# A change to a kernel

A Trainium2 kernel in raw Bass. Each change is traced through the code before it is run; then its result is given, and at the end why.

## The inputs

The reference program's inputs, by name, type and shape:

~~~text
L0_attn_x: float32 [4, 512, 256]
L0_attn_W_K: float32 [16, 128, 256]
L0_attn_W_Q: float32 [16, 128, 256]
L0_attn_W_V: float32 [16, 128, 256]
L0_attn_W_O: float32 [256, 2048]
L0_ffn_down_w: float32 [256, 128]
L0_ffn_down_b: float32 [128]
L0_ffn_up_w: float32 [128, 256]
L0_ffn_up_b: float32 [256]
L0_ffn_router_w: float32 [256, 8]
L0_ffn_router_b: float32 [8]
L0_ffn_shared_w1: float32 [128, 128]
L0_ffn_shared_b1: float32 [128]
L0_ffn_shared_w2: float32 [128, 128]
L0_ffn_shared_b2: float32 [128]
L0_ffn_core_w: float32 [256, 256]
L0_ffn_core_b: float32 [256]
L0_ffn_e0_w1: float32 [128, 128]
L0_ffn_e0_b1: float32 [128]
L0_ffn_e0_w2: float32 [128, 128]
L0_ffn_e0_b2: float32 [128]
L0_ffn_e1_w1: float32 [128, 256]
L0_ffn_e1_b1: float32 [256]
L0_ffn_e1_w2: float32 [256, 128]
L0_ffn_e1_b2: float32 [128]
L0_ffn_e2_w1: float32 [128, 384]
L0_ffn_e2_b1: float32 [384]
L0_ffn_e2_w2: float32 [384, 128]
L0_ffn_e2_b2: float32 [128]
L0_ffn_e3_w1: float32 [128, 512]
L0_ffn_e3_b1: float32 [512]
L0_ffn_e3_w2: float32 [512, 128]
L0_ffn_e3_b2: float32 [128]
L0_ffn_e4_w1: float32 [128, 128]
L0_ffn_e4_b1: float32 [128]
L0_ffn_e4_w2: float32 [128, 128]
L0_ffn_e4_b2: float32 [128]
L0_ffn_e5_w1: float32 [128, 256]
L0_ffn_e5_b1: float32 [256]
L0_ffn_e5_w2: float32 [256, 128]
L0_ffn_e5_b2: float32 [128]
L0_ffn_e6_w1: float32 [128, 384]
L0_ffn_e6_b1: float32 [384]
L0_ffn_e6_w2: float32 [384, 128]
L0_ffn_e6_b2: float32 [128]
L0_ffn_e7_w1: float32 [128, 512]
L0_ffn_e7_b1: float32 [512]
L0_ffn_e7_w2: float32 [512, 128]
L0_ffn_e7_b2: float32 [128]
L0_c: float32 [4, 256]
L0_wmod: float32 [256, 1536]
~~~

## The kernel

This version passes the check below. Parts that the changes do not touch are left out, as marked.

~~~python
from contextlib import ExitStack
import concourse.bass as bass
from concourse import mybir
F32 = mybir.dt.float32
F32R = mybir.dt.float32r
U32 = mybir.dt.uint32
ALU = mybir.AluOpType
ACT = mybir.ActivationFunctionType
AX = mybir.AxisListType
B, S, D, H, DH = 4, 512, 256, 16, 128
NU = B * H
NG = 4
HID = [128, 256, 384, 512, 128, 256, 384, 512]
NC = sum(HID) // 128
EXPERT = [e for e, h in enumerate(HID) for _ in range(h // 128)]
LAG = 3
EULER = 2.718281828459045
WARM = 56, 4, 18
INV = 1.0 / float(DH) ** 0.5
BIG = 3.0e38
F_W1, F_DOWN, F_CORE, F_SH1, F_SH2, F_UP, F_RT = 0, 2560, 2816, 3328, 3456, 3584, 3840
F_END = 3856
W2_END = NC * 128
C_ID, C_MASK, C_EXM, C_IOTA, C_COST, C_RB, C_ONE, C_END = 0, 128, 640, 800, 808, 816, 824, 832
B_DOWN, B_SH1, B_B1, B_SH2, B_END = 0, 1, 2, 22, 23
P_OFF = [0, 128, 384, 768]
S_AT = [(1, 0), (2, 256), (1, 128), (0, 0)]
S_ORDER = [(1, [0, 2]), (0, [3]), (2, [1])]
T_OFF = [0, 512, 1024, 896]
T_AT = [0, 0, 0, 384]
T_COLS = {0: (0, 512), 1: (512, 1024), 2: (1024, 1280)}
T_ORDER = [(2, [2]), (1, [1, 3]), (0, [0])]
def unit(u):
    return u // 16, (u % 16) // 4, u % 4
def attention_plan():
    pre, post = {}, {}
    fill = {}
    def put(where, i, *events):
        where.setdefault(i, []).extend(events)
    put(post, 0, ("mg",))
    put(post, 1, ("ms",))
    for b in (1, 2, 3):
        i = (0, 3, 6)[b - 1]
        fill[i] = [[("st", b, 0)], [("st", b, 1)], [("st", b, 2)], [("st", b, 3)]]
        fill[i + 1] = [[("nm", b, 0)], [("nm", b, 1)]]
        put(post, i + 1, ("h", b, 0))
        put(post, i + 1 + (b > 1), ("h", b, 1))
    for n in range(4, 16):
        put(pre, 16 * (n // 4 - 1) + 5 + 2 * (n % 4), ("wh", n))
    for n in range(16, 20):
        put(pre, 34 + n, ("wh", n))
    fill[20] = [[("d0", 0)], [("d0", 1)], [], [], [("d0", 2)]]
# ... lines 53 to 58 left out
    fill[58] = [[("rs", 0, 1), ("rs", 0, 2)]] + fill[58]
    put(post, 58, *[("rp", 0, c) for c in range(4)])
    fill[59] += [[], [("rs", 0, 3)], [("rs", 0, 4)]]
    fill[60] = [[("rs", 0, k)] for k in range(5, 10)]
    fill[61] = [[("rs", 0, k)] for k in range(10, 15)]
    put(post, 61, ("wt", 0))
    fill[62] = [[("st", 6, 0), ("st", 6, 1)], [("st", 6, 2)], [("st", 6, 3)], [("nm", 6, 0), ("nm", 6, 1)]]
    put(post, 61, ("wh", 20))
    plan = [("b1",), ("mod0",)] + [("st", 0, k) for k in range(4)] + [("silu",), ("wh", 0), ("wh", 1),
            ("nm", 0, 0), ("nm", 0, 1), ("mod",),
            ("h", 0, 0), ("h", 0, 1), ("wh", 2), ("q", 0), ("k", 0), ("v", 0, 0), ("S", 0), ("norm", 0), ("q", 1), ("k", 1), ("v", 0, 1), ("T", 0), ("wh", 3)]
    for i in range(NU):
        steps = list(fill.get(i, []))
        def add(*events):
            for ev in events:
                plan.append(ev)
                if steps and ev[0] in ("S", "q", "wo", "z", "v", "T"):
                    plan.extend(steps.pop(0))
        if i + 1 < NU:
            add(("S", i + 1))
        if i + 2 < NU:
            add(("q", i + 2), ("k", i + 2))
        if i + 1 < NU:
            add(("norm", i + 1))
        if i >= 2:
            add(("wo", i // 2 - 1, i % 2))
        add(*pre.get(i, []))
        add(("z", i))
        if i + 2 < NU:
            add(("v", i // 2 + 1, i % 2))
        if i + 1 < NU:
            add(("T", i + 1))
        plan += [ev for group in steps for ev in group]
        plan += post.get(i, [])
        if i + 2 == NU:
# ... lines 94 to 98 left out
    def put(t, j, *events):
        at.setdefault((t, j), []).extend(events)
# ... lines 101 to 121 left out
        def at_(i, *events):
            put(*divmod(i, NC + 1), *events)
# ... lines 124 to 142 left out
    chunks = B * (NC + 1)
# ... lines 144 to 159 left out
def EXP_OF(n):
    t, j = divmod(n, NC + 1)
    return t, (0 if j == 0 else 1 + EXPERT[j - 1])
MISC = {"h": True, "q": True, "k": True, "v": True, "z": True, "wo": False, "h2": True, "r": False,
        "dn": True, "up": False, "wt": False, "D": False, "mg": False, "ms": False, "dt": False}
BY_V = (0, 21, 22)
OWN = [("acc", B - 1, 8)]
def build(nc, x, ct, wmod, wat, wfa, wfb, cst, bcol, b2, ub, cb, out, scr, scw):
    plan = attention_plan() + ffn_plan()
    use, rd = {}, {}
    for ev in plan:
        if ev[0] in MISC:
# ... lines 172 to 182 left out
    for ev in plan:
        if ev[0] in ("h", "h2"):
            wo_before[ev] = sum(1 for w in plan[:plan.index(ev)] if w[0] == "wo")
    with ExitStack() as ctx:
        def sb(name, cols, dt=F32, parts=128):
            return ctx.enter_context(nc.sbuf_tensor(name, [parts, cols], dt))
        def sem(name):
            return ctx.enter_context(nc.semaphore(name))
        hh, hl = sb("hh", 4096, F32R), sb("hl", 4096, F32R)
        W = [sb("W0", 8192, F32R), sb("W1", 8192, F32R)]
        X = sb("X", 4096)
        tmp = sb("tmp", 1024)
        fb = sb("fb", 1024)
        stage = sb("stage", 2048)
        cc = sb("cc", C_END)
        gab = sb("gab", 2048)
        bc = sb("bc", B_END)
        rows = sb("rows", 128 + 1024, parts=8)
        oub = sb("oub", 256)
# ... lines 202 to 207 left out
        ri = sb("ri", 4)
# ... lines 209 to 216 left out
        with ExitStack() as att:
            def sa(name, cols, dt=F32):
                return att.enter_context(nc.sbuf_tensor(name, [128, cols], dt))
            vh, vl = sa("vh", 2048, F32R), sa("vl", 2048, F32R)
            qk = sa("qk", 2048, F32R)
            zt = sa("zt", 4096, F32R)
            pth, ptl = sa("pth", 1280, F32R), sa("ptl", 1280, F32R)
            PB = sa("PB", 1280)
        Gr = sb("Gr", 4096, F32R)
        ur = sb("ur", 2048, F32R)
        gxh, gxl = sb("gxh", 2048, F32R), sb("gxl", 2048, F32R)
        oh, ol = sb("oh", 512, F32R), sb("ol", 512, F32R)
        prod = sb("prod", 1024)
        gob = sb("gob", 256)
        PS = [ctx.enter_context(nc.psum_tensor(f"S{n}", [128, 512], F32)) for n in range(3)]
        PT = [ctx.enter_context(nc.psum_tensor(f"T{n}", [128, 512], F32)) for n in range(2)] + [PS[2]]
        M = [ctx.enter_context(nc.psum_tensor(f"M{n}", [128, 512], F32)) for n in range(3)]
        ident = cc[:, C_ID:C_ID + 128]
        mask = cc[:, C_MASK:C_MASK + 512]
        s_x = [sem(f"s_x{b}") for b in range(B)]
        s_ct, s_wm, s_wm2, s_c, s_b, s_bc, s_g = (sem(n) for n in ("s_ct", "s_wm", "s_wm2", "s_c", "s_b", "s_bc", "s_g"))
        s_st = [sem("s_st0"), sem("s_st1")]
        s_wh, s_wl, s_wd = sem("s_wh"), sem("s_wl"), sem("s_wd")
        s_sil, s_mod, s_mc, s_gr, s_gd = (sem(n) for n in ("s_sil", "s_mod", "s_mc", "s_gr", "s_gd"))
        mf, mh, me = sem("mf"), sem("mh"), sem("me")
        s_S, s_M, s_E, s_N, s_T = (sem(n) for n in ("s_S", "s_M", "s_E", "s_N", "s_T"))
        s_ph, s_pl = sem("s_ph"), sem("s_pl")
        s_v, s_a, s_mh = sem("s_v"), sem("s_a"), sem("s_mh")
        s_ve, s_r0, s_xn = sem("s_ve"), sem("s_r0"), sem("s_xn")
# ... lines 246 to 252 left out
        s_ri, s_P3, s_rt, s_st_ = sem("s_ri"), sem("s_P3"), sem("s_rt"), sem("s_st_")
# ... lines 254 to 257 left out
        s_fin, s_out = sem("s_fin"), sem("s_out")
        def bank(ev):
            return M[use[ev] % 3]
        def hT(b, k):
            s = slice(b * 1024 + k * 512, b * 1024 + k * 512 + 512)
            return hh[:, s], hl[:, s]
        def hTc(b, k, c):
            s = slice(b * 1024 + k * 512 + c * 128, b * 1024 + k * 512 + c * 128 + 128)
            return hh[:, s], hl[:, s]
        def wt(slot, at, n):
            return W[slot][:, at:at + n], W[slot][:, 4096 + at:4096 + at + n]
        def zs(h):
            return zt[:, h * 1024:h * 1024 + 512], zt[:, h * 1024 + 512:h * 1024 + 1024]
        def u_at(t):
            o = (t % 2) * 1024
            return ur[:, o:o + 512], ur[:, o + 512:o + 1024]
        def gx_at(t, k):
            o = (t % 2) * 1024 + k * 512
            return gxh[:, o:o + 512], gxl[:, o:o + 512]
        def acc_at(t):
            return stage[:, 1024 + (t % 2) * 512:1536 + (t % 2) * 512]
        def Gs(n):
            o = (n % 4) * 1024
            return Gr[:, o:o + 512], Gr[:, o + 512:o + 1024]
        def wb_at(i):
            o = (i % 2) * 512
            return (gab if i % 4 < 2 else tmp)[:, o:o + 512]
        def wT(t):
            return rows[0:8, 128 + (t % 2) * 512:640 + (t % 2) * 512]
        def xn_at(ev):
            return stage[:, 0:1024] if ev[:2] == ("h2", 3) else tmp[:]
        def lane(pair, a, n):
            return pair[0][:, a:a + n], pair[1][:, a:a + n]
        def piece(n):
            if n < 16:
                return wat[n // 4][:, (n % 4) * 1024:(n % 4) * 1024 + 1024], (n // 4) % 2, (n % 4) * 1024, 1024
            if n < 20:
                a = (n - 16) * 1024
                w = min(1024, F_END - a)
                return wfa[:, a:a + w], 0, a, w
            a = (n - 20) * 1024
            w = min(1024, W2_END - a)
            return wfb[:, a:a + w], 1, a, w
        def piece_after(n):
            if n < 8:
                return None
            if n < 20:
                return ("wo", 8 * (n // 4) - 9, 1)
            return ("v", NU // 2 - 1, 1)
        block = ctx.enter_context(nc.Block())
        @block.sync
        def _(sp):
            def load(n):
                src, _, _, w = piece(n)
                sp.dma_start(stage[:, (n % 2) * 1024:(n % 2) * 1024 + w], src).then_inc(s_st[n % 2], 16)
            def load_x(b):
                sp.dma_start(X[:, b * 1024:b * 1024 + 1024], x[:, b * 1024:b * 1024 + 1024]).then_inc(s_x[b], 16)
# ... lines 315 to 319 left out
            for ev in plan:
                if ev[0] == "ms":
                    sp.wait_ge(mf, use[ev] + 1)
                    load_x(2)
                    load_x(3)
                elif ev[0] == "wh":
                    n = ev[1]
                    if n == 2:
                        sp.dma_start(X[:, 2048:4096], wmod[:, 1024:3072]).then_inc(s_wm2, 16)
                        load_x(1)
                    if n + 2 < 23:
                        sp.wait_ge(s_wl, n) if n else sp.wait_ge(s_wd, 1)
                        load(n + 2)
                elif ev[0] == "wt":
                    t = ev[1]
                    sp.wait_ge(me, use[ev] + 1)
                    sp.dma_start(scw[8 * t:8 * t + 8, :], wT(t)).then_inc(s_ws[t], 16)
                elif ev[0] == "wl":
                    i = ev[1]
                    sp.wait_ge(s_ws[i // 8], 16)
                    if i < 2:
                        sp.wait_ge(me, use[("wo", NU // 2 - 1, 1)] + 1)
                    elif i < 4:
                        sp.wait_ge(mf, use[("h2", 2, 1)] + 1)
                    else:
                        sp.wait_ge(s_ac, acc_no[divmod(i - 4, 8)[0], (i - 4) % 8 + 1] + 1)
                    sp.dma_start(wb_at(i), scw[i:i + 1, :].broadcast_to([128, 512])).then_inc(s_wb[i % 4], 16)
                elif ev[0] == "up" and (ev[2] == 1 or ev[1] == B - 1):
                    _, t, c = ev
                    sp.wait_ge(s_fin, 2 * t + c + 1)
                    s = slice(t * 1024 + 512 * c * (t == B - 1), t * 1024 + 512 * (c + 1))
                    sp.dma_start(out[:, s], X[:, s]).then_inc(s_out, 16)
            sp.wait_ge(s_out, 16 * (B + 1))
        @block.gpsimd
        def _(pool):
            pool.memset(rs[:, 12:16], -0.5).then_inc(s_mh, 1)
            pool.memset(ebase[:], float(EULER)).then_inc(s_mh, 1)
            pool.dma_start(bc[:], bcol).then_inc(s_bc, 16)
            pool.dma_start(rows[:, 0:128], b2).then_inc(s_b, 16)
            pool.dma_start(oub[:], ub.broadcast_to([128, 256])).then_inc(s_b, 16)
            pool.dma_start(gab[:, 0:256], cb.broadcast_to([128, 256])).then_inc(s_b, 16)
            ln_no = 0
            for ev in plan:
# ... lines 363 to 368 left out
                if ev[0] == "mg":
                    rg, g1, g2 = rows[0:4, 640:1152], gab[0:4, 0:512], gab[0:4, 512:1024]
                    pool.wait_ge(s_ob, 2)
                    pool.wait_ge(me, use[ev] + 1)
                    pool.tensor_scalar(g2, rg, 0.0, 2.0, ALU.is_ge, ALU.mult).then_inc(s_gr, 1)
                    pool.wait_ge(s_gr, 1)
                    pool.tensor_scalar(g2, g2, -1.0, None, ALU.add).then_inc(s_gr, 1)
                    pool.wait_ge(s_gr, 2)
                    pool.tensor_tensor(g1, rg, g2, ALU.mult).then_inc(s_gr, 1)
                    pool.wait_ge(s_gr, 3)
                    pool.tensor_scalar(g1, g1, 0.25, None, ALU.max).then_inc(s_gr, 1)
                    pool.wait_ge(s_gr, 4)
                    pool.tensor_tensor(rg, g1, g2, ALU.mult).then_inc(s_gr, 1)
                    pool.wait_ge(s_gr, 5)
                    for n in range(2):
                        pool.dma_start(scr[n], rows[0:4, 640 + 256 * n:896 + 256 * n]).then_inc(s_gd, 16)
                    pool.wait_ge(s_gd, 32)
                    flat = scr.rearrange("(o a) b n -> o (a b n)", o=1)
                    pool.dma_start(gab[:], flat.broadcast_to([128, 2048])).then_inc(s_g, 16)
                if ev[0] == "acc" and ev[2] > 0 and ev not in OWN:
                    _, t, e = ev
                    i = 8 * t + e - 1
                    pool.wait_ge(s_ac, acc_no[(t, e)] + 1)
                    pool.wait_ge(s_pa, i) if i else None
                    pool.tensor_tensor(acc_at(t), acc_at(t), prod[:, (i % 2) * 512:(i % 2) * 512 + 512],
                                       ALU.add).then_inc(s_pa, 1)
                if ev[0] == "rp" or (ev[0] == "rs" and ev[2] == 9):
                    pool.wait_ge(s_rt, 15 * ev[1] + (3 if ev[0] == "rp" else 10))
                    if ev[0] == "rp":
                        w, dst, src = 8, rt[:, 64 + 8 * ev[2]:72 + 8 * ev[2]], rt[:, 32 + 8 * ev[2]:40 + 8 * ev[2]]
                    else:
                        w, dst, src = 4, rt[:, 168:172], rt[:, 160:164]
                    pool.tensor_tensor(dst, ebase[:, 0:w], src, ALU.pow).then_inc(s_le, 1)
                if ev[0] == "wh" and ev[1] not in BY_V:
                    n = ev[1]
# ... lines 404 to 406 left out
                    pool.tensor_tensor(lo, stage[:, (n % 2) * 1024:(n % 2) * 1024 + w], hi.bitcast(F32),
                                       ALU.subtract).then_inc(s_wl, 1)
                if ev[0] == "wo":
                    _, p, c2 = ev
                    a = unit(2 * p)[1] * 1024 + c2 * 512
                    pool.wait_ge(me, use[ev] + 1)
                    if p:
                        pool.wait_ge(s_y, 2 * p + c2 - 1)
                    pool.tensor_tensor(X[:, a:a + 512], X[:, a:a + 512], fb[:, c2 * 512:c2 * 512 + 512],
                                       ALU.add).then_inc(s_y, 1)
                if ev[0] == "hs":
                    _, t, k = ev
                    pool.wait_ge(me, use[("h2", t, 1)] + 1)
                    pool.wait_ge(mf, use[("h2", 3, 1)] + 1)
# ... lines 421 to 423 left out
                if ev[0] == "xb":
                    t = ev[1]
                    g = gab[:, 1024 + t * 256:1280 + t * 256]
                    if t:
                        pool.wait_ge(s_xb, 2 * t)
                    pool.wait_ge(s_xn, 2 * (B + t) + 2)
                    pool.wait_ge(s_g, 16)
                    pool.tensor_tensor(gob[:], oub[:], g, ALU.mult).then_inc(s_xb, 1)
                    pool.wait_ge(s_xb, 2 * t + 1)
                    y = X[:, t * 1024:t * 1024 + 1024].rearrange("p (a n) -> p a n", a=4)
                    gg = gob[:].rearrange("p (a n) -> p a n", a=1)
                    pool.tensor_tensor(y, y, gg.broadcast_to([128, 4, 256]), ALU.add).then_inc(s_xb, 1)
                if ev[0] == "up" and ev[1] < B - 1:
                    _, t, c = ev
# ... lines 438 to 442 left out
        def _(act):
            act.dma_start(sil[:, 0:8], ct).then_inc(s_ct, 16)
            act.dma_start(PB[:, 0:1024], wmod[:, 0:1024]).then_inc(s_wm, 16)
            def exps(u, ns):
                for n in ns:
                    bk, chunks = S_ORDER[n]
                    act.wait_ge(s_M, 3 * u + n + 1)
                    if u > 0 and n == 0:
                        act.wait_ge(s_N, u)
                    for i in chunks:
                        w = 128 * (i + 1)
                        a = S_AT[i][1]
                        ins = act.activation(PB[:, P_OFF[i]:P_OFF[i] + w], PS[bk][:, a:a + w], ACT.Exp,
                                             bias=nb[:, i:i + 1], scale=-1.0, accum_out=sm[:, i:i + 1])
                    ins.then_inc(s_E, 1)
            for ev in plan:
                kind = ev[0]
                if kind == "mod0":
                    act.wait_ge(s_ct, 16)
                    act.activation(sil[:, 8:16], sil[:, 0:8], ACT.Exp, scale=-1.0).then_inc(s_sil, 1)
                elif kind == "b1":
                    act.wait_ge(s_bc, 16)
                    act.activation(g0[:, 0:20], bc[:, B_B1:B_B1 + 20], ACT.Gelu).then_inc(s_g0, 1)
                elif kind == "wh":
# ... lines 467 to 469 left out
                    if piece_after(n):
                        act.wait_ge(mf, use[piece_after(n)] + 1)
                    act.copy(wt(slot, a, w)[0], stage[:, (n % 2) * 1024:(n % 2) * 1024 + w]).then_inc(s_wh, 1)
                elif kind in ("h", "h2"):
                    _, b, k = ev
# ... lines 475 to 480 left out
                    scale = modt[:, o + 8 + 4 * k + b:o + 9 + 4 * k + b]
                    act.activation(hT(b, k)[0], bank(ev)[:], ACT.Identity, bias=bias, scale=scale).then_inc(mh, 1)
                    act.activation(bank(ev)[:], bank(ev)[:], ACT.Identity, bias=bias, scale=scale).then_inc(s_v, 1)
                elif kind == "norm":
                    u = ev[1]
                    act.wait_ge(s_ri, u + 1)
                    p = PB[:, P_OFF[3]:P_OFF[3] + 512]
                    act.activation(p, p, ACT.Copy, scale=ri[:, 3:4]).then_inc(s_P3, 1)
                elif kind in ("q", "k", "v", "z"):
                    act.wait_ge(mf, use[ev] + 1)
# ... lines 491 to 495 left out
                        o = (ev[1] % 2) * 1024 + ev[2] * 512
                        dst = vh[:, o:o + 512]
                    else:
                        dst = zs(ev[1] % 4)[0]
                    act.copy(dst, bank(ev)[:]).then_inc(mh, 1)
                    if kind == "q" and ev[1] >= 2:
                        exps(ev[1] - 1, [1, 2])
                elif kind == "S":
                    u = ev[1]
                    exps(u, [0] if 1 <= u < NU - 1 else [0, 1, 2])
                elif kind == "T":
                    u = ev[1]
                    for n, (bk, _) in enumerate(T_ORDER):
                        a, z = T_COLS[bk]
                        act.wait_ge(s_T, 3 * u + n + 1)
                        act.copy(pth[:, a:z], PT[bk][:, 0:z - a]).then_inc(s_ph, 1)
                elif kind == "dn":
                    t = ev[1]
                    act.wait_ge(mf, use[ev] + 1)
                    if t == 0:
                        act.wait_ge(s_T, 3 * NU)
                    else:
                        act.wait_ge(me, use[("dn", t - 1)] + 1)
                    act.activation(u_at(t)[0], bank(ev)[:], ACT.Gelu,
                                   bias=bc[:, B_DOWN:B_DOWN + 1]).then_inc(mh, 1)
                    act.activation(bank(ev)[:], bank(ev)[:], ACT.Gelu,
                                   bias=bc[:, B_DOWN:B_DOWN + 1]).then_inc(s_v, 1)
# ... lines 523 to 530 left out
                elif kind == "w1":
# ... lines 532 to 534 left out
                    act.wait_ge(s_f1, n + 1)
                    act.activation(Gs(n)[0], PS[n % 3][:], ACT.Gelu, bias=bias).then_inc(s_gh, 1)
                    act.activation(PS[n % 3][:], PS[n % 3][:], ACT.Gelu, bias=bias).then_inc(s_v, 1)
        @block.tensor
        def _(pe):
            def mm3(o, lhs, rhs, start, stop, **kw):
                pe.matmul(o, lhs[0], rhs[0], start=start, stop=False, **kw)
                pe.matmul(o, lhs[0], rhs[1], start=False, stop=False, **kw)
                return pe.matmul(o, lhs[1], rhs[0], start=False, stop=stop, **kw)
            pe.wait_ge(s_z, 1)
            def warm(n):
                for _ in range(n):
                    pe.matmul(PT[0][:, 0:128], Dz[:], Dz[:], start=True, stop=True)
            warm(WARM[0])
            ln_no = 0
            for ev in plan:
# ... lines 551 to 592 left out
                elif kind in ("q", "k"):
                    g, b, h = unit(ev[1])
                    if h == 0:
                        pe.wait_ge(me, use[("h", b, 0)] + 1)
                        pc = 4 * g + (kind == "k")
                        pe.wait_ge(s_wl, pc) if pc else pe.wait_ge(s_wd, 1)
                    a = (kind == "k") * 1024 + h * 128
                    for k in range(2):
# ... lines 601 to 613 left out
                elif kind == "S":
# ... lines 615 to 620 left out
                    for n, (bk, chunks) in enumerate(S_ORDER):
                        if u > 0:
                            pe.wait_ge(s_E, 3 * u - 3 + n + 1)
                            if bk == 2:
                                pe.wait_ge(s_pl, 3 * u - 2)
                        for i in chunks:
                            a, w = S_AT[i][1], 128 * (i + 1)
                            ins = mm3(PS[bk][:, a:a + w], lane(q, 128 * i, 128), lane(kk, 0, w), True, True)
                        ins.then_inc(s_S, 1)
                elif kind == "T":
                    u = ev[1]
                    pe.wait_ge(s_N, u + 1)
                    pe.wait_ge(s_P3, u + 1)
                    for n, (bk, chunks) in enumerate(T_ORDER):
                        if u > 0:
                            pe.wait_ge(s_pl, 3 * u - 3 + n + 1)
                        for j in chunks:
                            a = T_AT[j]
                            for i in range(j, 4):
                                ins = pe.transpose(PT[bk][:, a + 128 * (i - j):a + 128 * (i - j) + 128],
                                                   PB[:, P_OFF[i] + 128 * j:P_OFF[i] + 128 * j + 128], ident)
                        ins.then_inc(s_T, 1)
                elif kind == "z":
                    u = ev[1]
                    h = u % 4
                    pe.wait_ge(me, use[("v", u // 2, 1)] + 1)
                    va = (u // 2 % 2) * 1024 + (u % 2) * 128
                    pe.wait_ge(s_pl, 3 * u + 3)
                    for j in range(4):
                        w = 512 - 128 * j
                        ins = mm3(o[:, 128 * j:512], (vh[:, va + 256 * j:va + 256 * j + 128],
                                                      vl[:, va + 256 * j:va + 256 * j + 128]),
                                  (pth[:, T_OFF[j]:T_OFF[j] + w], ptl[:, T_OFF[j]:T_OFF[j] + w]), j == 0, j == 3)
                    ins.then_inc(mf, 1)
                elif kind == "wo":
                    _, p, c2 = ev
# ... lines 657 to 659 left out
                    for c in range(2):
                        for n in range(2):
                            h = (2 * p + n) % 4
                            ins = mm3(o[:, 256 * c:256 * c + 256], lane(zs(h), 256 * c2 + 128 * c, 128),
                                      wt(g % 2, 3072 + 256 * h, 256), n == 0, n == 1)
                    ins.then_inc(mf, 1)
                elif kind == "r":
# ... lines 667 to 684 left out
                elif kind == "w1":
# ... lines 686 to 691 left out
                    else:
                        pe.wait_ge(s_E, 3 * NU)
                    a = F_SH1 if j == 0 else F_W1 + 128 * (j - 1)
                    mm3(PS[n % 3][:], wt(0, a, 128), u_at(t), True, True).then_inc(s_f1, 1)
                elif kind == "w2":
                    n = ev[1]
                    t, j = divmod(n, NC + 1)
                    X_ = acc_no[EXP_OF(n)]
                    first, last = first_chunk[EXP_OF(n)] == n, last_chunk[EXP_OF(n)] == n
                    pe.wait_ge(s_gl, n + 1)
                    if n == 0:
                        pe.wait_ge(s_pl, 3 * NU)
                    if t == 0 and j and (j - 1) % 8 == 0:
                        (pe.wait_ge(s_wl, 20) if j == 1 else pe.wait_ge(s_wd, 1 + (j - 1) // 8))
                    if first and X_ >= 2:
                        pe.wait_ge(s_ac, X_ - 1)
# ... lines 708 to 753 left out
        def _(v):
            chain = [0]
            s_l = ctx.enter_context(nc.semaphore("s_l"))
            def link(ins):
                chain[0] += 1
                ins.then_inc(s_l, 1)
                v.wait_ge(s_l, chain[0])
            def bcast(ap, shape):
                return ap.broadcast_to(shape)
            def per(ap):
                return bcast(ap.rearrange("p (a n) -> p a n", n=1), [128, 4, 8])
# ... lines 765 to 817 left out
            def silu():
                v.wait_ge(s_ct, 16)
                v.wait_ge(s_sil, 1)
                link(v.tensor_scalar(sil[:, 16:24], sil[:, 8:16], 1.0, None, ALU.add))
                link(v.reciprocal(sil[:, 16:24], sil[:, 16:24]))
                v.tensor_tensor(sil[:, 16:24], sil[:, 16:24], sil[:, 0:8], ALU.mult).then_inc(s_sil, 1)
            tmp_read = [use[("h", b, 1)] + 1 for b in range(B)] + [use[("h2", b, 1)] + 1 for b in range(B)]
            xv = 0
            for ev in plan:
# ... lines 827 to 889 left out
                elif kind in ("h", "h2"):
                    _, b, k = ev
                    hi, lo = hT(b, k)
                    xv += 1
                    v.wait_ge(mh, rd[ev] + 1)
                    v.wait_ge(s_v, xv)
                    v.tensor_tensor(lo, bank(ev)[:], hi.bitcast(F32), ALU.subtract).then_inc(me, 1)
                elif kind in ("q", "k", "v", "z"):
                    v.wait_ge(mh, rd[ev] + 1)
                    if kind == "q":
                        hi, lo = qk[:, 0:512], qk[:, 512:1024]
# ... lines 901 to 904 left out
                        s = slice(o, o + 512)
                        hi, lo = vh[:, s], vl[:, s]
                    else:
                        hi, lo = zs(ev[1] % 4)
                    v.tensor_tensor(lo, bank(ev)[:], hi.bitcast(F32), ALU.subtract).then_inc(me, 1)
                elif kind == "S":
                    u = ev[1]
                    if u > 0:
                        v.wait_ge(s_E, 3 * u)
                    else:
                        v.wait_ge(s_c, 16)
                    for n, (bk, chunks) in enumerate(S_ORDER):
                        v.wait_ge(s_S, 3 * u + n + 1)
                        for i in chunks:
                            a, w = S_AT[i][1], 128 * (i + 1)
                            ins = v.tensor_tensor_reduce(PS[bk][:, a:a + w], PS[bk][:, a:a + w],
                                                         mask[:, 512 - w:512], -INV, BIG, ALU.add, ALU.min,
                                                         nb[:, i:i + 1])
                        ins.then_inc(s_M, 1)
                elif kind == "norm":
                    u = ev[1]
                    v.wait_ge(s_E, 3 * u + 3)
                    if u:
                        v.wait_ge(s_P3, u)
                    v.reciprocal(ri[:], sm[:]).then_inc(s_ri, 1)
                    v.wait_ge(s_ri, u + 1)
                    for i in (1, 0, 2):
                        p = PB[:, P_OFF[i]:P_OFF[i] + 128 * (i + 1)]
                        ins = v.tensor_scalar(p, p, ri[:, i:i + 1], None, ALU.mult)
                    ins.then_inc(s_N, 1)
                elif kind == "T":
                    u = ev[1]
                    for n, (bk, _) in enumerate(T_ORDER):
                        a, z = T_COLS[bk]
                        v.wait_ge(s_ph, 3 * u + n + 1)
                        v.tensor_tensor(ptl[:, a:z], PT[bk][:, 0:z - a], pth[:, a:z].bitcast(F32),
                                        ALU.subtract).then_inc(s_pl, 1)
                elif kind == "wo":
                    _, p, c2 = ev
                    b = unit(2 * p)[1]
                    v.wait_ge(mf, use[ev] + 1)
                    if p:
                        v.wait_ge(s_y, 2 * p + c2 - 1)
                    if p == 0:
                        v.wait_ge(s_g, 16)
                    ga = gab[:, b * 256:b * 256 + 256].rearrange("p (a n) -> p a n", a=1)
                    v.tensor_tensor(fb[:, c2 * 512:c2 * 512 + 512].rearrange("p (a n) -> p a n", a=2),
                                    bank(ev)[:].rearrange("p (a n) -> p a n", a=2), bcast(ga, [128, 2, 256]),
                                    ALU.mult).then_inc(me, 1)
                elif kind in ("r", "rs"):
                    b, k = ev[1], (0 if kind == "r" else ev[2])
# ... lines 956 to 958 left out
                elif kind == "d0":
# ... lines 960 to 962 left out
                    if k == 0:
                        v.wait_ge(s_g0, 1)
                        a = g0[:, 0:20].rearrange("p (a n) -> p a n", n=1)
                        ex = cc[:, C_EXM:C_EXM + 160].rearrange("p (a n) -> p a n", n=8)
                        v.tensor_tensor(gz, ex, bcast(a, [128, 20, 8]), ALU.mult).then_inc(s_d0, 1)
                    elif k == 1:
                        v.wait_ge(s_d0, 1)
# ... lines 970 to 1044 left out
                elif kind == "dn":
                    v.wait_ge(mh, rd[ev] + 1)
                    xv += 1
                    v.wait_ge(s_v, xv)
                    hi, lo = u_at(ev[1])
                    v.tensor_tensor(lo, bank(ev)[:], hi.bitcast(F32), ALU.subtract).then_inc(me, 1)
                elif kind == "gx":
                    _, t, k = ev
# ... lines 1053 to 1055 left out
                    hi, lo = gx_at(t, k)
                    v.tensor_tensor(lo, stage[:, 512:1024], hi.bitcast(F32), ALU.subtract).then_inc(s_xl, 1)
                elif kind == "w1":
                    n = ev[1]
# ... lines 1060 to 1062 left out
                    hi, lo = Gs(n)
                    v.tensor_tensor(lo, PS[n % 3][:], hi.bitcast(F32), ALU.subtract).then_inc(s_gl, 1)
                elif kind == "up":
                    _, t, c2 = ev
                    v.wait_ge(mf, use[ev] + 1)
                    if t:
                        v.wait_ge(s_fin, 2 * t - 1 + c2)
                    fbuf = fb[:, 512 * c2:512 * c2 + 512]
                    f = fbuf.rearrange("p (a n) -> p a n", a=2)
                    g = gab[:, 1024 + t * 256:1280 + t * 256].rearrange("p (a n) -> p a n", a=1)
                    v.tensor_tensor(f, bank(ev)[:].rearrange("p (a n) -> p a n", a=2), bcast(g, [128, 2, 256]),
                                    ALU.mult).then_inc(me, 1)
                    if t == B - 1:
                        v.wait_ge(me, use[ev] + 1)
# ... lines 1077 to 1079 left out
def kernel(**inputs):
# ... lines 1081 to 1083 left out
    A = {k: np.asarray(v) for k, v in inputs.items()}
    f = "L0_ffn_"
    def rowsplit(w):
        k = w.shape[0] // 128
        return w.reshape(k, 128, -1).transpose(1, 0, 2).reshape(128, -1)
    def perhead(w):
        return w.reshape(4, 4, 128, 2, 128).transpose(0, 4, 3, 1, 2).reshape(4, 128, 1024)
    wo = A["L0_attn_W_O"].reshape(256, 4, 4, 128).transpose(1, 3, 2, 0).reshape(4, 128, 1024)
# ... lines 1092 to 1111 left out
    ins = {
        "x": rowsplit(A["L0_attn_x"].reshape(2048, 256)),
        "ct": rowsplit(np.ascontiguousarray(A["L0_c"].T)),
        "wmod": np.concatenate([rowsplit(wm[:, 0:512]), rowsplit(wm[:, 512:])], 1),
        "wat": wat, "wfa": wfa, "wfb": wfb, "cst": cst, "bcol": bcol, "b2": b2,
        "ub": A[f + "up_b"][None], "cb": A[f + "core_b"][None],
# ... lines 1118 to 1120 left out
    for name, a in ins.items():
        arrays["in_" + name] = np.ascontiguousarray(a)
        aps[name] = nc.dram_tensor("in_" + name, a.shape, F32, kind="ExternalInput").ap()
    out = nc.dram_tensor("out_0", (128, 4096), F32, kind="ExternalOutput").ap()
    scr = nc.dram_tensor("scr", (2, 4, 256), F32, kind="Internal").ap()
    scw = nc.dram_tensor("scw", (8 * B, 512), F32, kind="Internal").ap()
# ... lines 1127 to 1131 left out
~~~

## The check

Each version is built for the chip and then run in the instruction-level simulator with its race detector on. The run must end, and the outputs must be finite and agree with the reference within bounds. A version can fail by a data race, a semaphore race, a deadlock, NaN or inf, wrong values, a read of memory that it has not written, or a refusal by the build. The simulator fills memory that was never written with NaN and refuses most reads of bytes that still belong to an earlier tile. The race detector takes semaphore waits and drains, with what follows from them, as order. Queue order serves between TensorE's matmuls and transposes, except in the row-tile case below; on another engine it does not order a compute instruction's write after an earlier compute instruction's read, whatever the distance. It also counts as data races, when nothing orders them, two engines on one PSUM bank and 32-partition quadrant, reads included; two matmuls from different row tiles of one tiling mode into one bank and quadrant; and two Pool instructions in which different Q7 cores both read or both write the same 16 partitions, the cores being counted from each operand's start partition. A wait on an engine's compute instruction covers its earlier compute instructions. Most reads of SBUF or PSUM bytes last written under another tensor's name are refused, padding included.

## Change 1, to the kernel above

~~~diff
--- before.py
+++ after.py
@@ -26,10 +26,7 @@
 P_OFF = [0, 128, 384, 768]
 S_AT = [(1, 0), (2, 256), (1, 128), (0, 0)]
 S_ORDER = [(1, [0, 2]), (0, [3]), (2, [1])]
-T_OFF = [0, 512, 1024, 896]
-T_AT = [0, 0, 0, 384]
-T_COLS = {0: (0, 512), 1: (512, 1024), 2: (1024, 1280)}
-T_ORDER = [(2, [2]), (1, [1, 3]), (0, [0])]
+T_BLK = [(0, 4), (4, 3), (8, 2), (7, 1)]
 def unit(u):
     return u // 16, (u % 16) // 4, u % 4
 def attention_plan():
@@ -66,28 +63,31 @@
     put(post, 61, ("wh", 20))
     plan = [("b1",), ("mod0",)] + [("st", 0, k) for k in range(4)] + [("silu",), ("wh", 0), ("wh", 1),
             ("nm", 0, 0), ("nm", 0, 1), ("mod",),
-            ("h", 0, 0), ("h", 0, 1), ("wh", 2), ("q", 0), ("k", 0), ("v", 0, 0), ("S", 0), ("norm", 0), ("q", 1), ("k", 1), ("v", 0, 1), ("T", 0), ("wh", 3)]
+            ("h", 0, 0), ("h", 0, 1), ("wh", 2), ("q", 0), ("k", 0), ("v", 0, 0), ("S", 0), ("norm", 0), ("q", 1), ("k", 1), ("v", 0, 1),
+            ("S", 1), ("q", 2), ("k", 2), ("norm", 1), ("tr", 0), ("tr", 1), ("pt", 0), ("wh", 3)]
     for i in range(NU):
         steps = list(fill.get(i, []))
         def add(*events):
             for ev in events:
                 plan.append(ev)
-                if steps and ev[0] in ("S", "q", "wo", "z", "v", "T"):
+                if steps and ev[0] in ("S", "q", "wo", "z", "v"):
                     plan.extend(steps.pop(0))
+        if i + 2 < NU:
+            add(("S", i + 2))
+        if i + 3 < NU:
+            add(("q", i + 3), ("k", i + 3))
+        if i + 2 < NU:
+            add(("norm", i + 2))
         if i + 1 < NU:
-            add(("S", i + 1))
-        if i + 2 < NU:
-            add(("q", i + 2), ("k", i + 2))
-        if i + 1 < NU:
-            add(("norm", i + 1))
+            add(("pt", i + 1))
         if i >= 2:
             add(("wo", i // 2 - 1, i % 2))
         add(*pre.get(i, []))
+        if i + 2 < NU:
+            add(("v", i // 2 + 1, i % 2))
         add(("z", i))
         if i + 2 < NU:
-            add(("v", i // 2 + 1, i % 2))
-        if i + 1 < NU:
-            add(("T", i + 1))
+            add(("tr", i + 2))
         plan += [ev for group in steps for ev in group]
         plan += post.get(i, [])
         if i + 2 == NU:
@@ -195,7 +195,7 @@
         fb = sb("fb", 1024)
         stage = sb("stage", 2048)
         cc = sb("cc", C_END)
-        gab = sb("gab", 2048)
+        gab = sb("gab", 1024 + 1280)
         bc = sb("bc", B_END)
         rows = sb("rows", 128 + 1024, parts=8)
         oub = sb("oub", 256)
@@ -217,29 +217,32 @@
         with ExitStack() as att:
             def sa(name, cols, dt=F32):
                 return att.enter_context(nc.sbuf_tensor(name, [128, cols], dt))
+            qk = sa("qk", 2048, F32R)
+            PB = sa("PB", 1280)
             vh, vl = sa("vh", 2048, F32R), sa("vl", 2048, F32R)
-            qk = sa("qk", 2048, F32R)
-            zt = sa("zt", 4096, F32R)
-            pth, ptl = sa("pth", 1280, F32R), sa("ptl", 1280, F32R)
-            PB = sa("PB", 1280)
+            pth = [sa("pth0", 1280, F32R), sa("pth1", 1280, F32R)]
+            ptl = [sa("ptl0", 1280, F32R), sa("ptl1", 1280, F32R)]
+            zt = sa("zt", 2048, F32R)
+        ur = sb("ur", 2048, F32R)
         Gr = sb("Gr", 4096, F32R)
-        ur = sb("ur", 2048, F32R)
         gxh, gxl = sb("gxh", 2048, F32R), sb("gxl", 2048, F32R)
         oh, ol = sb("oh", 512, F32R), sb("ol", 512, F32R)
         prod = sb("prod", 1024)
         gob = sb("gob", 256)
         PS = [ctx.enter_context(nc.psum_tensor(f"S{n}", [128, 512], F32)) for n in range(3)]
-        PT = [ctx.enter_context(nc.psum_tensor(f"T{n}", [128, 512], F32)) for n in range(2)] + [PS[2]]
+        PT = [ctx.enter_context(nc.psum_tensor(f"T{n}", [128, 512], F32)) for n in range(2)]
         M = [ctx.enter_context(nc.psum_tensor(f"M{n}", [128, 512], F32)) for n in range(3)]
         ident = cc[:, C_ID:C_ID + 128]
+        Yt = gab[:, 1024:2304]
         mask = cc[:, C_MASK:C_MASK + 512]
         s_x = [sem(f"s_x{b}") for b in range(B)]
-        s_ct, s_wm, s_wm2, s_c, s_b, s_bc, s_g = (sem(n) for n in ("s_ct", "s_wm", "s_wm2", "s_c", "s_b", "s_bc", "s_g"))
+        s_ct, s_wm, s_wm2, s_c, s_b, s_bc, s_g, s_gb = (sem(n) for n in ("s_ct", "s_wm", "s_wm2", "s_c", "s_b", "s_bc", "s_g", "s_gb"))
         s_st = [sem("s_st0"), sem("s_st1")]
         s_wh, s_wl, s_wd = sem("s_wh"), sem("s_wl"), sem("s_wd")
         s_sil, s_mod, s_mc, s_gr, s_gd = (sem(n) for n in ("s_sil", "s_mod", "s_mc", "s_gr", "s_gd"))
         mf, mh, me = sem("mf"), sem("mh"), sem("me")
-        s_S, s_M, s_E, s_N, s_T = (sem(n) for n in ("s_S", "s_M", "s_E", "s_N", "s_T"))
+        s_S, s_M, s_E, s_N, s_ty = (sem(n) for n in ("s_S", "s_M", "s_E", "s_N", "s_ty"))
+        s_pt = [sem("s_pt0"), sem("s_pt1")]
         s_ph, s_pl = sem("s_ph"), sem("s_pl")
         s_v, s_a, s_mh = sem("s_v"), sem("s_a"), sem("s_mh")
         s_ve, s_r0, s_xn = sem("s_ve"), sem("s_r0"), sem("s_xn")
@@ -266,8 +269,24 @@
             return hh[:, s], hl[:, s]
         def wt(slot, at, n):
             return W[slot][:, at:at + n], W[slot][:, 4096 + at:4096 + at + n]
-        def zs(h):
-            return zt[:, h * 1024:h * 1024 + 512], zt[:, h * 1024 + 512:h * 1024 + 1024]
+        def z_half(u, c2):
+            e = u % 2
+            return 2 * e + c2 if u // 2 % 2 == 0 else e + 2 * c2
+        def zs(u):
+            n, m = z_half(u, 0), z_half(u, 1)
+            both = zt[:].rearrange("p (s a n) -> p s a n", s=4, a=2)[:, n:m + 1:m - n]
+            return both[:, :, 0], both[:, :, 1]
+        def zc(u, c2, c):
+            o = z_half(u, c2) * 512 + 128 * c
+            return zt[:, o:o + 128], zt[:, o + 256:o + 384]
+        def P_blocks(i, j0, n):
+            a = P_OFF[i] + 128 * j0
+            return PB[:, a:a + 128 * n].rearrange("p (j s c) -> p j c s", s=32, c=4)
+        def Y_blocks(k, n):
+            return Yt.rearrange("p (c k r) -> p k c r", c=4, k=10)[:, k:k + 3 * n - 2:3]
+        def pt_block(t, j):
+            k, n = T_BLK[j]
+            return t[:].rearrange("p (b k r) -> p k b r", b=4, k=10)[:, k:k + n]
         def u_at(t):
             o = (t % 2) * 1024
             return ur[:, o:o + 512], ur[:, o + 512:o + 1024]
@@ -344,6 +363,19 @@
                     else:
                         sp.wait_ge(s_ac, acc_no[divmod(i - 4, 8)[0], (i - 4) % 8 + 1] + 1)
                     sp.dma_start(wb_at(i), scw[i:i + 1, :].broadcast_to([128, 512])).then_inc(s_wb[i % 4], 16)
+                elif ev[0] == "tr":
+                    u = ev[1]
+                    sp.wait_ge(s_ty, u + 1)
+                    if u >= 2:
+                        sp.wait_ge(mf, use[("z", u - 2)] + 1)
+                    for b in range(4):
+                        src = Yt[32 * b:32 * b + 32, :].rearrange("p (c n) -> p c n", c=4)
+                        sp.dma_start(ptl[u % 2][:, 320 * b:320 * b + 320].bitcast(F32), src).then_inc(s_pt[u % 2], 16)
+                elif ev == ("z", NU - 1):
+                    sp.wait_ge(s_gd, 32)
+                    sp.wait_ge(s_pt[1], 64 * (NU // 2))
+                    flat = scr[1].rearrange("(o b) n -> o (b n)", o=1)
+                    sp.dma_start(gab[:, 1024:2048], flat.broadcast_to([128, 1024])).then_inc(s_gb, 16)
                 elif ev[0] == "up" and (ev[2] == 1 or ev[1] == B - 1):
                     _, t, c = ev
                     sp.wait_ge(s_fin, 2 * t + c + 1)
@@ -383,8 +415,8 @@
                     for n in range(2):
                         pool.dma_start(scr[n], rows[0:4, 640 + 256 * n:896 + 256 * n]).then_inc(s_gd, 16)
                     pool.wait_ge(s_gd, 32)
-                    flat = scr.rearrange("(o a) b n -> o (a b n)", o=1)
-                    pool.dma_start(gab[:], flat.broadcast_to([128, 2048])).then_inc(s_g, 16)
+                    flat = scr[0].rearrange("(o b) n -> o (b n)", o=1)
+                    pool.dma_start(gab[:, 0:1024], flat.broadcast_to([128, 1024])).then_inc(s_g, 16)
                 if ev[0] == "acc" and ev[2] > 0 and ev not in OWN:
                     _, t, e = ev
                     i = 8 * t + e - 1
@@ -414,6 +446,13 @@
                         pool.wait_ge(s_y, 2 * p + c2 - 1)
                     pool.tensor_tensor(X[:, a:a + 512], X[:, a:a + 512], fb[:, c2 * 512:c2 * 512 + 512],
                                        ALU.add).then_inc(s_y, 1)
+                if ev[0] == "pt":
+                    u = ev[1]
+                    for c in range(2):
+                        s = slice(640 * c, 640 * c + 640)
+                        pool.wait_ge(s_ph, 2 * u + c + 1)
+                        pool.tensor_tensor(ptl[u % 2][:, s], ptl[u % 2][:, s].bitcast(F32),
+                                           pth[u % 2][:, s].bitcast(F32), ALU.subtract).then_inc(s_pl, 1)
                 if ev[0] == "hs":
                     _, t, k = ev
                     pool.wait_ge(me, use[("h2", t, 1)] + 1)
@@ -427,7 +466,7 @@
                     if t:
                         pool.wait_ge(s_xb, 2 * t)
                     pool.wait_ge(s_xn, 2 * (B + t) + 2)
-                    pool.wait_ge(s_g, 16)
+                    pool.wait_ge(s_gb, 16)
                     pool.tensor_tensor(gob[:], oub[:], g, ALU.mult).then_inc(s_xb, 1)
                     pool.wait_ge(s_xb, 2 * t + 1)
                     y = X[:, t * 1024:t * 1024 + 1024].rearrange("p (a n) -> p a n", a=4)
@@ -448,7 +487,7 @@
                     bk, chunks = S_ORDER[n]
                     act.wait_ge(s_M, 3 * u + n + 1)
                     if u > 0 and n == 0:
-                        act.wait_ge(s_N, u)
+                        act.wait_ge(s_ty, u)
                     for i in chunks:
                         w = 128 * (i + 1)
                         a = S_AT[i][1]
@@ -496,25 +535,24 @@
                         o = (ev[1] % 2) * 1024 + ev[2] * 512
                         dst = vh[:, o:o + 512]
                     else:
-                        dst = zs(ev[1] % 4)[0]
-                    act.copy(dst, bank(ev)[:]).then_inc(mh, 1)
+                        dst = zs(ev[1])[0]
+                    src = bank(ev)[:].rearrange("p (s n) -> p s n", s=2) if kind == "z" else bank(ev)[:]
+                    act.copy(dst, src).then_inc(mh, 1)
                     if kind == "q" and ev[1] >= 2:
                         exps(ev[1] - 1, [1, 2])
                 elif kind == "S":
                     u = ev[1]
                     exps(u, [0] if 1 <= u < NU - 1 else [0, 1, 2])
-                elif kind == "T":
+                elif kind == "pt":
                     u = ev[1]
-                    for n, (bk, _) in enumerate(T_ORDER):
-                        a, z = T_COLS[bk]
-                        act.wait_ge(s_T, 3 * u + n + 1)
-                        act.copy(pth[:, a:z], PT[bk][:, 0:z - a]).then_inc(s_ph, 1)
+                    act.wait_ge(s_pt[u % 2], 64 * (u // 2 + 1))
+                    for c in range(2):
+                        s = slice(640 * c, 640 * c + 640)
+                        act.copy(pth[u % 2][:, s], ptl[u % 2][:, s].bitcast(F32)).then_inc(s_ph, 1)
                 elif kind == "dn":
                     t = ev[1]
                     act.wait_ge(mf, use[ev] + 1)
-                    if t == 0:
-                        act.wait_ge(s_T, 3 * NU)
-                    else:
+                    if t:
                         act.wait_ge(me, use[("dn", t - 1)] + 1)
                     act.activation(u_at(t)[0], bank(ev)[:], ACT.Gelu,
                                    bias=bc[:, B_DOWN:B_DOWN + 1]).then_inc(mh, 1)
@@ -621,36 +659,20 @@
                     for n, (bk, chunks) in enumerate(S_ORDER):
                         if u > 0:
                             pe.wait_ge(s_E, 3 * u - 3 + n + 1)
-                            if bk == 2:
-                                pe.wait_ge(s_pl, 3 * u - 2)
                         for i in chunks:
                             a, w = S_AT[i][1], 128 * (i + 1)
                             ins = mm3(PS[bk][:, a:a + w], lane(q, 128 * i, 128), lane(kk, 0, w), True, True)
                         ins.then_inc(s_S, 1)
-                elif kind == "T":
-                    u = ev[1]
-                    pe.wait_ge(s_N, u + 1)
-                    pe.wait_ge(s_P3, u + 1)
-                    for n, (bk, chunks) in enumerate(T_ORDER):
-                        if u > 0:
-                            pe.wait_ge(s_pl, 3 * u - 3 + n + 1)
-                        for j in chunks:
-                            a = T_AT[j]
-                            for i in range(j, 4):
-                                ins = pe.transpose(PT[bk][:, a + 128 * (i - j):a + 128 * (i - j) + 128],
-                                                   PB[:, P_OFF[i] + 128 * j:P_OFF[i] + 128 * j + 128], ident)
-                        ins.then_inc(s_T, 1)
                 elif kind == "z":
                     u = ev[1]
                     h = u % 4
                     pe.wait_ge(me, use[("v", u // 2, 1)] + 1)
                     va = (u // 2 % 2) * 1024 + (u % 2) * 128
-                    pe.wait_ge(s_pl, 3 * u + 3)
+                    pe.wait_ge(s_pl, 2 * u + 2)
                     for j in range(4):
-                        w = 512 - 128 * j
                         ins = mm3(o[:, 128 * j:512], (vh[:, va + 256 * j:va + 256 * j + 128],
                                                       vl[:, va + 256 * j:va + 256 * j + 128]),
-                                  (pth[:, T_OFF[j]:T_OFF[j] + w], ptl[:, T_OFF[j]:T_OFF[j] + w]), j == 0, j == 3)
+                                  (pt_block(pth[u % 2], j), pt_block(ptl[u % 2], j)), j == 0, j == 3)
                     ins.then_inc(mf, 1)
                 elif kind == "wo":
                     _, p, c2 = ev
@@ -660,7 +682,7 @@
                     for c in range(2):
                         for n in range(2):
                             h = (2 * p + n) % 4
-                            ins = mm3(o[:, 256 * c:256 * c + 256], lane(zs(h), 256 * c2 + 128 * c, 128),
+                            ins = mm3(o[:, 256 * c:256 * c + 256], zc(2 * p + n, c2, c),
                                       wt(g % 2, 3072 + 256 * h, 256), n == 0, n == 1)
                     ins.then_inc(mf, 1)
                 elif kind == "r":
@@ -699,8 +721,6 @@
                     X_ = acc_no[EXP_OF(n)]
                     first, last = first_chunk[EXP_OF(n)] == n, last_chunk[EXP_OF(n)] == n
                     pe.wait_ge(s_gl, n + 1)
-                    if n == 0:
-                        pe.wait_ge(s_pl, 3 * NU)
                     if t == 0 and j and (j - 1) % 8 == 0:
                         (pe.wait_ge(s_wl, 20) if j == 1 else pe.wait_ge(s_wd, 1 + (j - 1) // 8))
                     if first and X_ >= 2:
@@ -905,8 +925,9 @@
                         s = slice(o, o + 512)
                         hi, lo = vh[:, s], vl[:, s]
                     else:
-                        hi, lo = zs(ev[1] % 4)
-                    v.tensor_tensor(lo, bank(ev)[:], hi.bitcast(F32), ALU.subtract).then_inc(me, 1)
+                        hi, lo = zs(ev[1])
+                    src = bank(ev)[:].rearrange("p (s n) -> p s n", s=2) if kind == "z" else bank(ev)[:]
+                    v.tensor_tensor(lo, src, hi.bitcast(F32), ALU.subtract).then_inc(me, 1)
                 elif kind == "S":
                     u = ev[1]
                     if u > 0:
@@ -930,15 +951,15 @@
                     v.wait_ge(s_ri, u + 1)
                     for i in (1, 0, 2):
                         p = PB[:, P_OFF[i]:P_OFF[i] + 128 * (i + 1)]
-                        ins = v.tensor_scalar(p, p, ri[:, i:i + 1], None, ALU.mult)
-                    ins.then_inc(s_N, 1)
-                elif kind == "T":
-                    u = ev[1]
-                    for n, (bk, _) in enumerate(T_ORDER):
-                        a, z = T_COLS[bk]
-                        v.wait_ge(s_ph, 3 * u + n + 1)
-                        v.tensor_tensor(ptl[:, a:z], PT[bk][:, 0:z - a], pth[:, a:z].bitcast(F32),
-                                        ALU.subtract).then_inc(s_pl, 1)
+                        v.tensor_scalar(p, p, ri[:, i:i + 1], None, ALU.mult).then_inc(s_N, 1)
+                    if u:
+                        v.wait_ge(s_pt[(u - 1) % 2], 64 * ((u - 1) // 2 + 1))
+                    for n, i in enumerate((1, 0, 2)):
+                        v.wait_ge(s_N, 3 * u + n + 1)
+                        v.transpose(Y_blocks(i, i + 1), P_blocks(i, 0, i + 1))
+                    v.wait_ge(s_P3, u + 1)
+                    v.transpose(Y_blocks(3, 3), P_blocks(3, 0, 3))
+                    v.transpose(Y_blocks(7, 1), P_blocks(3, 3, 1)).then_inc(s_ty, 1)
                 elif kind == "wo":
                     _, p, c2 = ev
                     b = unit(2 * p)[1]
@@ -1067,6 +1088,8 @@
                     v.wait_ge(mf, use[ev] + 1)
                     if t:
                         v.wait_ge(s_fin, 2 * t - 1 + c2)
+                    elif c2 == 0:
+                        v.wait_ge(s_gb, 16)
                     fbuf = fb[:, 512 * c2:512 * c2 + 512]
                     f = fbuf.rearrange("p (a n) -> p a n", a=2)
                     g = gab[:, 1024 + t * 256:1280 + t * 256].rearrange("p (a n) -> p a n", a=1)
~~~

### Trace

1. The diff, in order.
 - Constants: `T_OFF`, `T_AT`, `T_COLS` and `T_ORDER` give way to `T_BLK`.
 - Plan prologue: `S 1`, `q 2`, `k 2`, `norm 1`, `tr 0`, `tr 1` and `pt 0` are added and `T 0` is dropped.
 - Plan loop: S, q, k and norm run one unit further ahead, `v` moves before `z`, and `tr` follows `z`.
 - `gab` grows to 2304 columns; its columns 1024:2304 become `Yt`.
 - Attention tensors: `pth` and `ptl` are doubled, `zt` is halved, and `ur` moves before `Gr`.
 - PSUM: `PT[2]` (an alias of `PS[2]`) goes.
 - Semaphores: `s_gb`, `s_ty`, `s_pt` are added and `s_T` goes.
 - New views: `z_half`, `zs`, `zc`, `P_blocks`, `Y_blocks`, `pt_block`.
 - SP gets the `tr` DMAs and the late load of the second `gab` half.
 - Pool: `mg` loads half of `gab`, `pt` subtracts, `xb` waits on `s_gb`.
 - ACT: `exps` waits on `s_ty`, `z` copies in two pieces, `pt` copies, `dn` loses a wait.
 - PE: the `T` block and its waits go; `z` and `wo` have new operands; `w2` loses a wait.
 - VectorE: `norm` transposes into `Yt`; `up` waits on `s_gb`.

2. Block mapping. `P_blocks` reads key 4s+c of block j, and `Y_blocks(k, n)` uses slots k, k+3, and so on. For i = 0 the slot is 0; for i = 1, slots 1, 4; for i = 2, slots 2, 5, 8; for i = 3, slots 3, 6, 9 and then 7.
 - `T_BLK` reads j = 0 from 0..3 (i = 0..3), j = 1 from 4..6 (i = 1..3), j = 2 from 8, 9 (i = 2, 3) and j = 3 from 7. All ten agree.
 - The VectorE transpose works on 32×32 blocks only, as the Trainium skill's VectorE page states. Therefore Y[32b+s, c, slot, r] = P[32b+r, 4s+c].
 - The DMA for b flattens (s, c) into partition 4s+c and lands at column 320b. `pt_block` orders slot, b, r, which is query 128i+32b+r. The values are right.

3. `Yt` and `ptl` reuse. Can `norm` 1 overwrite `Yt` while `tr 0` reads it? `v.wait_ge(s_pt[(u - 1) % 2], 64 * ((u - 1) // 2 + 1))` gives `s_pt[0]` ≥ 64, the total of four DMAs at 16 each. Closed.
 - Can `tr 2` overwrite `ptl[0]` while `z 0` reads? `sp.wait_ge(mf, use[("z", u - 2)] + 1)` closes it. It also keeps the next increments of `s_pt[0]` behind the `pt 0` wait, since `z 0` needs `s_pl` ≥ 2.
 - ACT reads `ptl` before Pool rewrites it in place; Pool waits `s_ph` ≥ 2u+c+1 first.

4. `PB` reuse. `exps` for unit u begins after `s_ty` ≥ u. The last transpose of `norm` u-1 carries that increment, so the earlier transposes are covered. The part scaled by ACT is covered by VectorE's `s_P3` wait. Closed.

5. `zt` with four half-slots. An even pair puts unit e in halves 2e, 2e+1; an odd pair in e, e+2. Does `z 2` (halves 0, 2) overwrite pair 0 too early? Iteration 2 places `wo 0 0`, which reads halves 0 and 2, before `z 2`. `z 3` takes halves 1, 3 after `wo 0 1`. Matmuls complete in program order, so the `mf` wait for `z` covers the earlier `wo`. Closed.

6. `gab`. `mg` uses columns 0:1024 only. SP reloads 1024:2048 after `s_pt[1]` ≥ 64·32, the last `tr` (unit 63), and `s_gb` gates `up` and `xb`. Closed in the printed lines.

7. Space. Attention goes from 14080 to 14592 columns and `gab` adds 256, about 3 KiB in all. Some allocations are left out, so the total cannot be formed and no verdict is drawn.

8. Plan order with the longer lead, worked by hand. Does every producer still precede its consumer on each in-order engine? In the old loop, `q 4` came at i = 2 (`i + 2`). In the new loop it comes at i = 1 through `add(("q", i + 3), ("k", i + 3))`.
 - `unit(4)` is g = 0, b = 1, h = 0. PE therefore meets `pe.wait_ge(me, use[("h", b, 0)] + 1)` with b = 1 while handling `q 4`.
 - Where is `("h", 1, 0)`? `i = (0, 3, 6)[b - 1]` gives i = 0 for b = 1, and `put(post, i + 1, ("h", b, 0))` puts it in `post[1]`. These lines are not in the diff. `post` of iteration 1 is appended by `plan += post.get(i, [])` after every other event of iteration 1.
 - Fill events aside, the new order in iteration 1 is therefore `S 3`, `q 4`, `k 4`, `norm 3`, `pt 2`, `v 1 1`, `z 1`, `tr 3`, and then post: `ms`, `h 1 0`, `h 1 1`.
 - Old order: `h 1 0` at the end of iteration 1, `q 4` in iteration 2. That was just early enough.

9. Can some other engine raise `me` for `h 1 0` while PE is held? `me` is one counter, indexed by plan order of uses. The `h` increment is issued by VectorE in its `h` branch, after its `q 4` branch. The `q` branch starts with `v.wait_ge(mh, rd[ev] + 1)`. ACT raises that `mh` only after `act.wait_ge(mf, use[ev] + 1)` for `q 4`, and `mf` for `q 4` comes from PE's matmuls, which stand behind the blocked wait.
 - Cycle: PE waits for `me` past `h 1 0`; VectorE is held at `q 4`; ACT is held at `q 4`; `q 4` needs PE.
 - The other `me` increments cannot fill the gap: `use[("h", 1, 0)]` exceeds `use[("q", 4)]`, so the threshold needs at least `q 4`'s own increment. PE's `h` lines (within 551 to 592) are left out, but the argument does not need them.

10. Could the left-out lines 53 to 58 place another, earlier `("h", 1, 0)`? Part of `attention_plan` is left out; the printed `put` for b = 1 is unconditional and unchanged, and the old schedule depended on it.
 - b = 2 has the same strain: `q 8` moves to iteration 5, after `h 2 0` (post 4) but before `h 2 1` (post 5). The run never gets that far.

11. Is anything met earlier? Up to iteration 1 the new accesses (among them `tr 0`, `tr 1`, `pt 0`, `pt 1`, `z 0`, `tr 2`) closed in steps 3 to 5. Operand legality: VectorE transposes SBUF to SBUF with three free dims, and the DMAs take their partitions from dim 0 on both sides. Nothing printed shows a refusal.

12. Weighing. The data path of the new transpose is sound and its semaphores balance. The plan, however, asks for `q 4` before the `h` that feeds it, on queues that run in plan order. That stop is certain on every schedule and comes early, before any output. The forecast is a deadlock; a build refusal on an unseen space total is the lesser possibility.

Verdict before the run: it deadlocks (chance of passing: 4 in 100).

### Result

The version deadlocked.

~~~text
DeadlockException: Deadlock detected!
simulate(): machine quiescent with 28 timeline(s) still parked — deadlock:
  core 0 I-1425: parked on SemWait { wait: SyncWait { sync_type: semaphore, id: 122, ant_name: Some("mf"), wait_mode: sem_ge_imm, wait_value: Some(16), wait_reg: None }, receive_overhead_ns: 8 }
  core 0 I-3403: parked on SemWait { wait: SyncWait { sync_type: semaphore, id: 124, ant_name: Some("me"), wait_mode: sem_ge_imm, wait_value: Some(21), wait_reg: None }, receive_overhead_ns: 12 }
  core 0 I-648: parked on SemWait { wait: SyncWait { sync_type: semaphore, id: 132, ant_name: Some("s_ph"), wait_mode: sem_ge_imm, wait_value: Some(5), wait_reg: None }, receive_overhead_ns: 35 }
[cut]
~~~

## Trying a fix

Steps 8 and 9 found it. `me` ≥ 21 is PE at `q 4`, since `use[("h", 1, 0)]` is 20; `mf` ≥ 16 is ACT at `q 4`, use 15; `s_ph` ≥ 5 is Pool at `pt 2`. The message is cut. `h 1` must precede iteration 1; `h 2 1`, iteration 5.

~~~diff
--- before.py
+++ after.py
@@ -40,7 +40,8 @@
         i = (0, 3, 6)[b - 1]
         fill[i] = [[("st", b, 0)], [("st", b, 1)], [("st", b, 2)], [("st", b, 3)]]
-        fill[i + 1] = [[("nm", b, 0)], [("nm", b, 1)]]
-        put(post, i + 1, ("h", b, 0))
-        put(post, i + 1 + (b > 1), ("h", b, 1))
+        n = i + (b > 1)
+        fill.setdefault(n, []).extend([[("nm", b, 0)], [("nm", b, 1)]])
+        put(post, n, ("h", b, 0))
+        put(post, n + (b > 2), ("h", b, 1))
     for n in range(4, 16):
         put(pre, 16 * (n // 4 - 1) + 5 + 2 * (n % 4), ("wh", n))
~~~

`h 1 0` and `h 1 1` now end iteration 0, both `h 2` events end iteration 4, and `h 3` stays in 7 and 8, so each precedes `q 4`, `q 8` and `q 12`. Counters taken from `use` follow the plan. No space is added. The risks are left-out `nm`, `h` and `ms` lines that assume the old place after `ms`, and a race beyond iteration 1 that the deadlock hid. A pass is somewhat more likely than not. Chance of passing: 66 in 100.

The patched version passed the check.

The run confirms that the plan now reaches its end with correct outputs; the patched version was not run on a chip. The patch cures the fault and keeps the longer lead. It gives up some interleaving: iteration 0 has six fill groups and four events that take one, so both `nm 1` groups follow `tr 2`. The printed wait asks only that `h 1 0` come before `q 4`, which follows `S 3` in iteration 1. That `h 1 1` must precede `q 4`, and `h 2 1` must precede `q 8`, rested on left-out lines, and no run tested either move alone.

## Why change 1 failed

The rule comes from the code: each engine walks one plan in order, so a wait needs a producer that the walk can reach. Before the change, `i + 2` put `q 4` in iteration 2, after `post[1]` and `S 3`. That order was all that protected it. The debugging page of the Trainium skill counts unsatisfiable semaphore waits as a cause of hangs, so a chip would likely hang too.

The trace in hindsight. The forecast was right, and steps 8 and 9 decided it. Step 9 did not list Pool, which waited one stop further back, at `pt 2`.

Step 7 rested on left-out allocations; its printed sums recount, 14080 to 14592 columns plus 256. Step 10 rested partly on left-out lines: `q 8` does precede the old `h 2 1`, but a wait on that half is not printed. The patched version has both `h 2` events in `post[4]`, before `q 8` in iteration 5. Its pass also settles space, operands and the transpose path of steps 2 to 6 for the build and simulator.

To carry over. When a change pulls a consumer earlier in a plan that every engine walks in order, recompute the position of each producer it waits on, including producers placed by unchanged lines.
